# A change to a kernel

A Trainium2 kernel in Tile. Each change is traced through the code before it is run; then its result is given, and at the end why.

## The inputs

From the reference program:

~~~python
kernel_name = 'mk_adj_preln_d2_adj_512_32636e'
def setup_inputs(seed: int = 0):
    np.random.seed(seed)
    _w = jnp.asarray
    def _rec_inputs():
        import jax
        import jax.numpy as jnp
        _gk = jax.random.key(seed)
        x = 7.22e-05 + 1 * jax.random.normal(jax.random.fold_in(_gk, 1), (64, 256, 512), jnp.float32)
        _w = (1.0 + jnp.arange(256, dtype=jnp.float32)) ** -0.5
        _w = _w / _w.mean()
        _pij = jnp.clip(0.015625 * _w[:, None] * _w[None, :], 0.0, 1.0)
        _a = jax.random.uniform(jax.random.fold_in(_gk, 2), (256, 256)) < _pij
        _a = jnp.logical_or(_a, jnp.eye(256, dtype=bool))
        adj = _a.astype(jnp.int32)
        return x, adj
    x, adj = _rec_inputs()
    def _L0_gnn_setup():
        import jax, jax.numpy as jnp
        import numpy as np
        B, N, D = (8, 2048, 512)
        NEG_SLOPE = 0.2
        key = jax.random.key(seed)
        k1, k2, k3, k4, k5 = jax.random.split(key, 5)
        x = jax.random.normal(k1, (B, N, D), dtype=jnp.float32)
        adj = jax.random.randint(k2, (N, N), 0, 2, dtype=jnp.int32)
        adj = jnp.maximum(adj, jnp.eye(N, dtype=jnp.int32))
        W = jax.random.normal(k3, (D, D), dtype=jnp.float32) * (1.0 / np.sqrt(D))
        a_src = jax.random.normal(k4, (D,), dtype=jnp.float32) * (1.0 / np.sqrt(D))
        a_dst = jax.random.normal(k5, (D,), dtype=jnp.float32) * (1.0 / np.sqrt(D))
        return {'x': x, 'adj': adj, 'W': W, 'a_src': a_src, 'a_dst': a_dst}
    _L0_gnn_all = _L0_gnn_setup()
    _L0_gnn_in = {k: v for k, v in _L0_gnn_all.items() if k in ('W', 'a_src', 'a_dst', )}
    del _L0_gnn_all
    def _L1_gnn_setup():
        import jax, jax.numpy as jnp
        import numpy as np
        D_MODEL = 512
        NUM_HEADS = 8
        D_HEAD = D_MODEL // NUM_HEADS
        B, N = (4, 2048)
        key = jax.random.key(seed)
        ks = jax.random.split(key, 10)
        s = 1.0 / np.sqrt(D_MODEL)
        inp = {'h': jax.random.normal(ks[0], (B, N, D_MODEL), dtype=jnp.float32), 'adj': jax.random.randint(ks[1], (N, N), 0, 2, dtype=jnp.int32), 'Wq': jax.random.uniform(ks[2], (D_MODEL, D_MODEL), jnp.float32, -s, s), 'bq': jax.random.uniform(ks[3], (D_MODEL,), jnp.float32, -s, s), 'Wk': jax.random.uniform(ks[4], (D_MODEL, D_MODEL), jnp.float32, -s, s), 'bk': jax.random.uniform(ks[5], (D_MODEL,), jnp.float32, -s, s), 'Wv': jax.random.uniform(ks[6], (D_MODEL, D_MODEL), jnp.float32, -s, s), 'bv': jax.random.uniform(ks[7], (D_MODEL,), jnp.float32, -s, s), 'Wo': jax.random.uniform(ks[8], (D_MODEL, D_MODEL), jnp.float32, -s, s), 'bo': jax.random.uniform(ks[9], (D_MODEL,), jnp.float32, -s, s)}
        return inp
    _L1_gnn_all = _L1_gnn_setup()
    _L1_gnn_in = {k: v for k, v in _L1_gnn_all.items() if k in ('Wq', 'bq', 'Wk', 'bk', 'Wv', 'bv', 'Wo', 'bo', )}
    del _L1_gnn_all
    return {
        "x": x,
        "adj": adj,
        "L0_gnn_W": _L0_gnn_in["W"],
        "L0_gnn_a_src": _L0_gnn_in["a_src"],
        "L0_gnn_a_dst": _L0_gnn_in["a_dst"],
        "L1_gnn_Wq": _L1_gnn_in["Wq"],
        "L1_gnn_bq": _L1_gnn_in["bq"],
        "L1_gnn_Wk": _L1_gnn_in["Wk"],
        "L1_gnn_bk": _L1_gnn_in["bk"],
        "L1_gnn_Wv": _L1_gnn_in["Wv"],
        "L1_gnn_bv": _L1_gnn_in["bv"],
        "L1_gnn_Wo": _L1_gnn_in["Wo"],
        "L1_gnn_bo": _L1_gnn_in["bo"],
    }
~~~

## The kernel

This version passes the check below.

~~~python
from contextlib import ExitStack
from functools import partial
import concourse.bass as bass
import concourse.tile as tile
from concourse import mybir
from concourse.masks import make_identity
from concourse._compat import with_exitstack
F32 = mybir.dt.float32
I32 = mybir.dt.int32
AF = mybir.ActivationFunctionType
ALU = mybir.AluOpType
AX = mybir.AxisListType
PSUM = bass.MemoryType.PSUM
P = 128
HEADS = 8
NEG_SLOPE = 0.2
EPS = 1e-5
MASKED = -3.0e38
FLOOR = -1.0e30
GB = 1
@with_exitstack
def kernel_body(
    ctx: ExitStack,
    tc: tile.TileContext,
    x: bass.AP,
    adj: bass.AP,
    w: bass.AP,
    a_src: bass.AP,
    a_dst: bass.AP,
    wqT: bass.AP,
    bq: bass.AP,
    wkT: bass.AP,
    bk: bass.AP,
    wvT: bass.AP,
    bv: bass.AP,
    woT: bass.AP,
    bo: bass.AP,
    out: bass.AP,
):
    nc = tc.nc
    B, N, D = x.shape
    NC = N // P
    DC = D // P
    NT = GB * NC
    TOK = NT * P
    G = B // GB
    DH = D // HEADS
    SCALE = 1.0 / DH**0.5
    assert D == 512 and N == 256 and B % GB == 0 and DH == 64
    const = ctx.enter_context(tc.tile_pool(name="const", bufs=1))
    dram = ctx.enter_context(tc.tile_pool(name="dram", bufs=1, space=bass.MemoryType.DRAM))
    x_rows = x.rearrange("b n d -> (b n) d")
    out_rows = out.rearrange("b n d -> (b n) d")
    def load_w(src, name):
        t = const.tile([P, DC, D], F32, tag=name, name=name)
        nc.sync.dma_start(t, src.rearrange("(c p) e -> p c e", p=P))
        return t
    def load_row(src, name):
        t = const.tile([P, D], F32, tag=name, name=name)
        nc.gpsimd.dma_start(t, bass.AP(tensor=src.tensor, offset=src.offset, ap=[[0, P], [1, D]]))
        return t
    def load_col(src, name):
        t = const.tile([P, DC], F32, tag=name, name=name)
        nc.gpsimd.dma_start(t, src.rearrange("(c p) -> p c", p=P))
        return t
    ident = const.tile([P, P], F32, tag="ident", name="ident")
    make_identity(nc, ident)
    ones = const.tile([P, P], F32, tag="ones", name="ones")
    nc.gpsimd.memset(ones, 1.0)
    minus_half = const.tile([P, NT], F32, tag="minus_half", name="minus_half")
    nc.gpsimd.memset(minus_half, -0.5)
    w_sb = load_w(w, "w_sb")
    a_src_c = load_col(a_src, "a_src_c")
    a_dst_c = load_col(a_dst, "a_dst_c")
    adj_sb = const.tile([P, NC, N], I32, tag="adj_sb", name="adj_sb")
    nc.gpsimd.dma_start(adj_sb, adj.rearrange("(c p) m -> p c m", p=P))
    wq_sb = load_w(wqT, "wq_sb")
    wk_sb = load_w(wkT, "wk_sb")
    wv_sb = load_w(wvT, "wv_sb")
    wo_sb = load_w(woT, "wo_sb")
    bq_c = load_col(bq, "bq_c")
    bk_c = load_col(bk, "bk_c")
    bv_c = load_col(bv, "bv_c")
    bo_b = load_row(bo, "bo_b")
    bqs_c = const.tile([P, DC], F32, tag="bqs_c", name="bqs_c")
    nc.vector.tensor_scalar_mul(bqs_c, bq_c, SCALE)
    def norm_stats(xt, nm, small):
        mv = small.tile([P, NT, 2], F32, tag="mv", name=f"mv{nm}")
        for t in range(NT):
            st = small.tile([P, 6], F32, tag="st", name=f"st{nm}_{t}")
            nc.vector.bn_stats(st, xt[:, t, :])
            nc.vector.bn_aggr(mv[:, t, :], st)
        ve = small.tile([P, NT], F32, tag="ve", name=f"ve{nm}")
        nc.vector.tensor_scalar_add(ve, mv[:, :, 1], EPS)
        rstd = small.tile([P, NT], F32, tag="rstd", name=f"rstd{nm}")
        nc.gpsimd.tensor_tensor(rstd, ve, minus_half, op=ALU.pow)
        return mv, rstd
    def project_rows(dst, hT, w_t, t):
        for c in range(DC):
            nc.tensor.matmul(
                dst, hT[:, c, t * P : (t + 1) * P], w_t[:, c, :], start=(c == 0), stop=(c == DC - 1)
            )
    def project_T(dst, hT, w_t, e):
        for c in range(DC):
            nc.tensor.matmul(
                dst, w_t[:, c, e * P : (e + 1) * P], hT[:, c, :], start=(c == 0), stop=(c == DC - 1)
            )
    flag = const.tile([1, 1], I32, tag="flag", name="flag")
    def bounded():
        big = ctx_b.enter_context(tc.tile_pool(name="big", bufs=2))
        work = ctx_b.enter_context(tc.tile_pool(name="work", bufs=2))
        small = ctx_b.enter_context(tc.tile_pool(name="small", bufs=3))
        ps_mm = ctx_b.enter_context(tc.tile_pool(name="ps_mm", bufs=4, space=PSUM))
        ps_sc = ctx_b.enter_context(tc.tile_pool(name="ps_sc", bufs=2, space=PSUM))
        ps_av = ctx_b.enter_context(tc.tile_pool(name="ps_av", bufs=1, space=PSUM))
        def bank(shape, name):
            return ps_mm.tile(shape, F32, tag="mm", name=name)
        xts, qkv = {}, {}
        late = []
        def load_group(g):
            xt = big.tile([P, NT, D], F32, tag="x", name=f"x_{g}", bufs=6)
            src = x_rows[g * TOK : (g + 1) * TOK, :].rearrange("(t p) d -> p t d", p=P)
            for t in range(0, NT, 2):
                nc.sync.dma_start(xt[:, t : t + 2, :], src[:, t : t + 2, :])
            xts[g] = xt
        load_group(0)
        wT = work.tile([P, DC, D], F32, tag="wT", name="wT", bufs=1)
        for e in range(DC):
            pt = bank([P, D], f"pwT_{e}")
            for c in range(DC):
                nc.tensor.transpose(
                    pt[:, c * P : (c + 1) * P], w_sb[:, c, e * P : (e + 1) * P], ident
                )
            (nc.scalar.copy if e % 2 else nc.vector.tensor_copy)(wT[:, e, :], pt)
        wa = {}
        for nm, col in (("src", a_src_c), ("dst", a_dst_c)):
            pa = bank([P, D], f"pwa_{nm}")
            for e in range(DC):
                nc.tensor.matmul(
                    pa,
                    col[:, e : e + 1].to_broadcast([P, P]),
                    wT[:, e, :],
                    start=(e == 0),
                    stop=(e == DC - 1),
                )
            wa[nm] = const.tile([P, D], F32, tag=f"wa_{nm}", name=f"wa_{nm}")
            nc.vector.tensor_copy(wa[nm], pa)
        adj_f = work.tile([P, NC, N], F32, tag="eb", name="adj_f")
        nc.vector.tensor_scalar(adj_f, adj_sb, 0.0, None, op0=ALU.not_equal)
        maskT = const.tile([P, NC, N], F32, tag="maskT", name="maskT")
        pm = bank([P, NC, N], "pmask")
        for m in range(NC):
            for c in range(NC):
                nc.tensor.transpose(
                    pm[:, m, c * P : (c + 1) * P], adj_f[:, c, m * P : (m + 1) * P], ident
                )
        nc.scalar.copy(maskT, pm)
        def constants():
            pb = bank([P, D], "pbias")
            for c in range(DC):
                nc.tensor.matmul(
                    pb,
                    bv_c[:, c : c + 1].to_broadcast([P, P]),
                    wo_sb[:, c, :],
                    start=(c == 0),
                    stop=(c == DC - 1),
                )
            nc.vector.tensor_add(bo_b, pb, bo_b)
            yield 3.5
            ok = const.tile([P, 2 * DC + 5], F32, tag="ok", name="ok")
            diag = const.tile([P, P], F32, tag="diag", name="diag")
            nc.vector.memset(diag, 0.0)
            nc.vector.memset(diag[0:DH, 0:DH], 1.0)
            nc.vector.memset(diag[DH:P, DH:P], 1.0)
            rows = const.tile([P, 2 * DC], F32, tag="rows", name="rows")
            for j in range(2 * DC):
                w_t, e = (wq_sb, wk_sb)[j // DC], j % DC
                pg = bank([P, P], f"pgram_{j}")
                for c in range(DC):
                    wc = w_t[:, c, e * P : (e + 1) * P]
                    nc.tensor.matmul(pg, wc, wc, start=(c == 0), stop=(c == DC - 1))
                gm = work.tile([P, P], F32, tag="gram", name=f"gram_{j}")
                nc.vector.tensor_mul(gm, pg, diag)
                yield 1.0
                pg = bank([P, P], f"pgram2_{j}")
                nc.tensor.matmul(pg, gm, gm, start=True, stop=True)
                gm = work.tile([P, P], F32, tag="gram", name=f"gram2_{j}")
                nc.vector.tensor_copy(gm, pg)
                yield 0.3
                pg = bank([P, P], f"pgram4_{j}")
                nc.tensor.matmul(pg, gm, gm, start=True, stop=True)
                ab = work.tile([P, P], F32, tag="gabs", name=f"gabs_{j}", bufs=1)
                nc.scalar.activation(ab, pg, AF.Abs, accum_out=rows[:, j : j + 1])
                yield 0.3
            nc.vector.tensor_scalar(ok[:, 0 : 2 * DC], rows, 0.66, None, op0=ALU.is_le)
            junk = work.tile([P, D], F32, tag="junk", name="junk_b")
            sq = const.tile([P, 4], F32, tag="sq", name="sq")
            nc.vector.memset(sq, 0.0)
            for j, nm in enumerate(("src", "dst")):
                nc.vector.scalar_tensor_tensor(
                    junk, wa[nm], 1.0, wa[nm], op0=ALU.mult, op1=ALU.mult, accum_out=sq[:, j : j + 1]
                )
            for j, src in enumerate((bq, bk)):
                row = work.tile([1, D], F32, tag="brow", name=f"brow_{j}", bufs=1)
                nc.gpsimd.dma_start(row, src.rearrange("(o e) -> o e", o=1))
                nc.vector.scalar_tensor_tensor(
                    junk[0:1, :], row, 1.0, row, op0=ALU.mult, op1=ALU.mult,
                    accum_out=sq[0:1, 2 + j : 3 + j],
                )
            nc.vector.tensor_scalar(ok[:, 2 * DC : 2 * DC + 2], sq[:, 0:2], 1.95, None, op0=ALU.is_le)
            nc.vector.tensor_scalar(ok[:, 2 * DC + 2 : 2 * DC + 4], sq[:, 2:4], 1.0, None, op0=ALU.is_le)
            big_v = const.tile([P, 1], F32, tag="big_v", name="big_v")
            sqv = work.tile([P, D], F32, tag="junk", name="junk_v")
            svs = const.tile([P, DC], F32, tag="svs", name="svs")
            for c in range(DC):
                nc.vector.scalar_tensor_tensor(
                    sqv, wv_sb[:, c, :], 1.0, wv_sb[:, c, :], op0=ALU.mult, op1=ALU.mult,
                    accum_out=svs[:, c : c + 1],
                )
            nc.vector.tensor_reduce(big_v, svs, AX.X, ALU.add)
            nc.vector.tensor_scalar(
                ok[:, 2 * DC + 4 : 2 * DC + 5], big_v, 1.0e8, None, op0=ALU.is_le
            )
            okm = const.tile([P, 1], F32, tag="okm", name="okm")
            nc.vector.tensor_reduce(okm, ok, AX.X, ALU.min)
            yield 0.0
            pk = bank([1, 1], "pok")
            nc.tensor.matmul(pk, okm, ones[:, 0:1], start=True, stop=True)
            nc.vector.tensor_scalar(flag, pk, P - 0.5, None, op0=ALU.is_lt)
            yield 0.2
        def layer0(g):
            if g + 1 < G:
                load_group(g + 1)
            xt = xts[g]
            mv, rstd = norm_stats(xt, f"0_{g}", small)
            nmr = small.tile([P, NT], F32, tag="nmr", name=f"nmr_{g}")
            nc.vector.scalar_tensor_tensor(
                nmr, mv[:, :, 0], -1.0, rstd, op0=ALU.mult, op1=ALU.mult
            )
            yield 0.0
            h = big.tile([P, NT, D], F32, tag="h", name=f"h_{g}", bufs=2)
            es = small.tile([P, NT], F32, tag="es", name=f"es_{g}")
            ed = small.tile([P, NT], F32, tag="ed", name=f"ed_{g}")
            for t in range(NT):
                nc.scalar.activation(
                    h[:, t, :], xt[:, t, :], AF.Relu, bias=nmr[:, t : t + 1], scale=rstd[:, t : t + 1]
                )
                for dst, a in ((es, "src"), (ed, "dst")):
                    junk = work.tile([P, D], F32, tag="junk", name=f"junk_{g}_{t}")
                    nc.vector.scalar_tensor_tensor(
                        junk, h[:, t, :], 1.0, wa[a], op0=ALU.mult, op1=ALU.mult,
                        accum_out=dst[:, t : t + 1],
                    )
                if t % 2:
                    yield 0.0
            pe = bank([P, TOK], f"pe_{g}")
            for t in range(NT):
                nc.tensor.transpose(
                    pe[:, t * P : (t + 1) * P], es[:, t : t + 1].to_broadcast([P, P]), ident
                )
            xs = work.tile([P, 2, TOK], F32, tag="xs", name=f"xs_{g}")
            xd = small.tile([P, 2, NT], F32, tag="xd", name=f"xd_{g}")
            for j, slope in enumerate((1.0, NEG_SLOPE)):
                nc.scalar.activation(xd[:, j, :], ed, AF.Exp, scale=slope)
                nc.scalar.activation(xs[:, j, :], pe, AF.Exp, scale=slope)
            yield 0.25
            em, esum = {}, {}
            for b in range(GB):
                cols = slice(b * N, (b + 1) * N)
                eb = work.tile([P, NC, N], F32, tag="eb", name=f"eb_{g}_{b}")
                for m in range(NC):
                    t = b * NC + m
                    e1 = work.tile([P, N], F32, tag="e1", name=f"e1_{g}_{t}")
                    nc.vector.tensor_scalar_mul(e1, xs[:, 0, cols], xd[:, 0, t : t + 1])
                    nc.vector.scalar_tensor_tensor(
                        eb[:, m, :], xs[:, 1, cols], xd[:, 1, t : t + 1], e1, op0=ALU.mult, op1=ALU.max
                    )
                em[b] = work.tile([P, NC, N], F32, tag="em", name=f"em_{g}_{b}")
                nc.gpsimd.tensor_tensor(em[b], eb, maskT, op=ALU.mult)
                esum[b] = work.tile([P, N], F32, tag="esum", name=f"esum_{g}_{b}")
                nc.gpsimd.tensor_tensor(esum[b], em[b][:, 0, :], em[b][:, 1, :], op=ALU.add)
                yield 0.0
            uT = big.tile([P, DC, TOK], F32, tag="uT", name=f"uT_{g}", bufs=1)
            rs = work.tile([P, TOK], F32, tag="rs", name=f"rs_{g}", bufs=1)
            ps = bank([P, TOK], f"ps_{g}")
            for b in range(GB):
                nc.tensor.matmul(
                    ps[:, b * N : (b + 1) * N], ones, esum[b], start=True, stop=True
                )
            nc.vector.tensor_scalar_max(rs, ps, 1e-38)
            nc.vector.reciprocal(rs, rs)
            yield 0.45
            for b in range(GB):
                for dp in range(0, DC, 2):
                    pu = bank([P, 2, N], f"pu_{g}_{b}_{dp}")
                    for d in range(2):
                        for m in range(NC):
                            nc.tensor.matmul(
                                pu[:, d, :],
                                h[:, b * NC + m, (dp + d) * P : (dp + d + 1) * P],
                                em[b][:, m, :],
                                start=(m == 0),
                                stop=(m == NC - 1),
                            )
                    nc.vector.tensor_mul(
                        uT[:, dp : dp + 2, b * N : (b + 1) * N],
                        pu,
                        rs[:, b * N : (b + 1) * N]
                        .rearrange("p (o n) -> p o n", o=1)
                        .to_broadcast([P, 2, N]),
                    )
                    yield 1.7
            for t in range(NT):
                po = bank([P, D], f"po0_{g}_{t}")
                project_rows(po, uT, w_sb, t)
                nc.vector.tensor_add(xt[:, t, :], po, xt[:, t, :])
                yield 3.43
        def projections(g):
            xt = xts[g]
            mv, rstd = norm_stats(xt, f"1_{g}", small)
            yield 0.0
            hT = big.tile([P, DC, TOK], F32, tag="hT", name=f"hT_{g}", bufs=1)
            for t in range(NT):
                xn = work.tile([P, D], F32, tag="xn", name=f"xn_{g}_{t}")
                nc.vector.tensor_scalar(
                    xn, xt[:, t, :], mv[:, t, 0:1], rstd[:, t : t + 1],
                    op0=ALU.subtract, op1=ALU.mult,
                )
                yield 0.0
                pt = bank([P, DC, P], f"pt_{g}_{t}")
                for c in range(DC):
                    nc.tensor.transpose(pt[:, c, :], xn[:, c * P : (c + 1) * P], ident)
                nc.scalar.activation(hT[:, :, t * P : (t + 1) * P], pt, AF.Relu)
                nc.gpsimd.tensor_tensor(xt[:, t, :], xt[:, t, :], bo_b, op=ALU.add)
                yield 0.44
            qT = big.tile([P, DC, TOK], F32, tag="qT", name=f"qT_{g}")
            kT = big.tile([P, DC, TOK], F32, tag="kT", name=f"kT_{g}")
            v = big.tile([P, NT, D], F32, tag="v", name=f"v_{g}")
            qkv[g] = qT, kT, v
            for e in range(DC):
                pq = bank([P, TOK], f"pq_{g}_{e}")
                project_T(pq, hT, wq_sb, e)
                nc.scalar.activation(
                    qT[:, e, :], pq, AF.Identity, bias=bqs_c[:, e : e + 1], scale=SCALE
                )
                yield 1.72
                pk = bank([P, TOK], f"pk_{g}_{e}")
                project_T(pk, hT, wk_sb, e)
                nc.vector.tensor_scalar_add(kT[:, e, :], pk, bk_c[:, e : e + 1])
                yield 1.72
            for t in range(NT):
                pv = bank([P, D], f"pv_{g}_{t}")
                project_rows(pv, hT, wv_sb, t)
                nc.scalar.copy(v[:, t, :], pv)
                yield 3.43
        def attention(g):
            xt = xts.pop(g)
            qT, kT, v = qkv.pop(g)
            probs, banks, aTs = {}, {}, {}
            units = [(b, e) for b in range(GB) for e in range(DC)]
            def scores(b, e):
                ex = work.tile([P, 2, NC, N], F32, tag="ex", name=f"ex_{g}_{b}_{e}")
                psc = [
                    ps_sc.tile([P, NC, N], F32, tag="sc", name=f"psc_{g}_{b}_{e}_{r}")
                    for r in range(2)
                ]
                for m in range(NC):
                    for r in range(2):
                        rows = slice(r * DH, (r + 1) * DH)
                        nc.tensor.matmul(
                            psc[r][:, m, :],
                            kT[rows, e, b * N + m * P : b * N + (m + 1) * P],
                            qT[rows, e, b * N : (b + 1) * N],
                            start=True,
                            stop=True,
                        )
                for r in range(2):
                    nc.scalar.activation(ex[:, r, :, :], psc[r], AF.Exp)
                pm = work.tile([P, 2, NC, N], F32, tag="pm", name=f"pm_{g}_{b}_{e}")
                for r in range(2):
                    nc.vector.tensor_mul(pm[:, r, :, :], ex[:, r, :, :], maskT)
                sm = work.tile([P, 2, N], F32, tag="sm", name=f"sm_{g}_{b}_{e}")
                nc.gpsimd.tensor_tensor(sm, pm[:, :, 0, :], pm[:, :, 1, :], op=ALU.add)
                probs[b, e] = pm, sm
            def values(b, e):
                pm, sm = probs.pop((b, e))
                i = e % 2
                if i == 0:
                    banks[b] = [
                        ps_av.tile([P, 2, N], F32, tag=tag, name=f"{tag}_{g}_{b}_{e}")
                        for tag in ("pav", "psm")
                    ]
                pav, psm = banks[b]
                for m in range(NC):
                    for r in range(2):
                        h = 2 * e + r
                        nc.tensor.matmul(
                            pav[r * DH : (r + 1) * DH, i, :],
                            v[:, b * NC + m, h * DH : (h + 1) * DH],
                            pm[:, r, m, :],
                            start=(m == 0),
                            stop=(m == NC - 1),
                        )
                for r in range(2):
                    nc.tensor.matmul(
                        psm[r * DH : (r + 1) * DH, i, :],
                        ones[:, 0:DH],
                        sm[:, r, :],
                        start=True,
                        stop=True,
                    )
                if i == 0:
                    return
                if e == 1:
                    aTs[b] = work.tile([P, DC, N], F32, tag="aT", name=f"aT_{g}_{b}")
                rc = work.tile([P, 2, N], F32, tag="rc", name=f"rc_{g}_{b}_{e}")
                nc.vector.reciprocal(rc, psm)
                nc.vector.tensor_mul(aTs[b][:, e - 1 : e + 1, :], pav, rc)
            def finish(t):
                b, c = divmod(t, NC)
                po = bank([P, D], f"po1_{g}_{t}")
                project_rows(po, aTs[b], wo_sb, c)
                nc.vector.tensor_add(xt[:, t, :], po, xt[:, t, :])
                row = (g * NT + t) * P
                nc.sync.dma_start(out_rows[row : row + P, :], xt[:, t, :])
            for n, unit in enumerate(units):
                scores(*unit)
                yield 0.9
                if late:
                    late.pop(0)()
                    yield 1.3 if n == 0 else 3.43
                if n:
                    values(*units[n - 1])
                    yield 1.3
            late.append(partial(values, *units[-1]))
            late.extend(partial(finish, t) for t in range(NT))
        stages = [
            [layer0, 11.5, 0.0],
            [projections, 21.5, 1.1],
            [attention, 15.7, 2.2],
        ]
        state = [dict(g=0, gen=None, done=0.0) for _ in stages]
        side = constants()
        while any(s["g"] < G for s in state):
            keys = []
            for k, s in enumerate(state):
                if s["g"] < G and (k == 0 or state[k - 1]["g"] > s["g"]):
                    keys.append((s["g"] + s["done"] / stages[k][1] + stages[k][2], k))
            _, k = min(keys)
            s = state[k]
            if s["gen"] is None:
                s["gen"], s["done"] = stages[k][0](s["g"]), 0.0
            cost = next(s["gen"], None)
            if cost is None:
                s["g"], s["gen"], s["done"] = s["g"] + 1, None, 0.0
            else:
                s["done"] += cost
            if k == 0 and side is not None and state[0]["g"] > 0:
                if next(side, None) is None:
                    side = None
        assert side is None
        for do in late:
            do()
    def general():
        big = ctx_g.enter_context(tc.tile_pool(name="gbig", bufs=1))
        work = ctx_g.enter_context(tc.tile_pool(name="gwork", bufs=2))
        small = ctx_g.enter_context(tc.tile_pool(name="gsmall", bufs=2))
        ps_mm = ctx_g.enter_context(tc.tile_pool(name="gps_mm", bufs=2, space=PSUM))
        ps_tr = ctx_g.enter_context(tc.tile_pool(name="gps_tr", bufs=2, space=PSUM))
        ps_sc = ctx_g.enter_context(tc.tile_pool(name="gps_sc", bufs=2, space=PSUM))
        a_src_b = big.tile([P, D], F32, tag="a_src_b", name="a_src_b")
        a_dst_b = big.tile([P, D], F32, tag="a_dst_b", name="a_dst_b")
        for t, src in ((a_src_b, a_src), (a_dst_b, a_dst)):
            nc.gpsimd.dma_start(
                t, bass.AP(tensor=src.tensor, offset=src.offset, ap=[[0, P], [1, D]])
            )
        mbias = big.tile([P, NC, N], F32, tag="mbias", name="mbias")
        nc.vector.tensor_scalar(mbias, adj_sb, 0.0, MASKED, op0=ALU.is_equal, op1=ALU.mult)
        def normed_T(xt, nm):
            mv, rstd = norm_stats(xt, nm, small)
            hT = big.tile([P, DC, TOK], F32, tag="ghT", name=f"ghT{nm}")
            for t in range(NT):
                xn = work.tile([P, D], F32, tag="gxn", name=f"gxn{nm}_{t}")
                nc.vector.tensor_scalar(
                    xn, xt[:, t, :], mv[:, t, 0:1], rstd[:, t : t + 1],
                    op0=ALU.subtract, op1=ALU.mult,
                )
                pt = ps_tr.tile([P, DC, P], F32, tag="gtr", name=f"gpt{nm}_{t}")
                for c in range(DC):
                    nc.tensor.transpose(pt[:, c, :], xn[:, c * P : (c + 1) * P], ident)
                nc.scalar.activation(hT[:, :, t * P : (t + 1) * P], pt, AF.Relu)
            return hT
        def numerators(z, nm, floor):
            nmx = small.tile([P, 1], F32, tag="gnmx", name=f"gnmx{nm}")
            nc.vector.tensor_reduce(nmx, z, AX.X, ALU.max)
            nc.vector.tensor_scalar(nmx, nmx, FLOOR, -1.0, op0=ALU.max, op1=ALU.mult)
            pr = work.tile([P, N], F32, tag="gpr", name=f"gpr{nm}")
            sm = small.tile([P, 1], F32, tag="gsm", name=f"gsm{nm}")
            nc.scalar.activation(pr, z, AF.Exp, bias=nmx, accum_out=sm)
            if floor:
                nc.vector.tensor_scalar_max(sm, sm, floor)
            rc = small.tile([P, 1], F32, tag="grc", name=f"grc{nm}")
            nc.vector.reciprocal(rc, sm)
            pp = ps_tr.tile([P, NC, P], F32, tag="gtr", name=f"gpp{nm}")
            for m in range(NC):
                nc.tensor.transpose(pp[:, m, :], pr[:, m * P : (m + 1) * P], ident)
            pT = work.tile([P, NC, P], F32, tag="gpT", name=f"gpT{nm}")
            nc.vector.tensor_copy(pT, pp)
            return pT, rc
        with tc.For_i(0, G * TOK, TOK) as at:
            xt = big.tile([P, NT, D], F32, tag="gx", name="gx")
            nc.sync.dma_start(
                xt, x_rows[bass.ds(at, TOK), :].rearrange("(t p) d -> p t d", p=P)
            )
            hT = normed_T(xt, "0")
            wh = big.tile([P, NT, D], F32, tag="gwh", name="gwh")
            es = small.tile([P, NT], F32, tag="ges", name="ges")
            ed = small.tile([P, NT], F32, tag="ged", name="ged")
            for t in range(NT):
                pw = ps_mm.tile([P, D], F32, tag="gmm", name=f"gpw_{t}")
                project_rows(pw, hT, w_sb, t)
                nc.scalar.copy(wh[:, t, :], pw)
                for dst, a in ((ed, a_dst_b), (es, a_src_b)):
                    junk = work.tile([P, D], F32, tag="gjunk", name=f"gjunk_{t}")
                    nc.vector.scalar_tensor_tensor(
                        junk, wh[:, t, :], 1.0, a, op0=ALU.mult, op1=ALU.mult,
                        accum_out=dst[:, t : t + 1],
                    )
            for b in range(GB):
                per = ps_tr.tile([P, N], F32, tag="gtr", name=f"gper_{b}")
                for c in range(NC):
                    t = b * NC + c
                    nc.tensor.transpose(
                        per[:, c * P : (c + 1) * P], ed[:, t : t + 1].to_broadcast([P, P]), ident
                    )
                for c in range(NC):
                    t = b * NC + c
                    z = work.tile([P, N], F32, tag="gz", name=f"gz_{t}")
                    nc.vector.scalar_tensor_tensor(
                        z, per, es[:, t : t + 1], mbias[:, c, :], op0=ALU.add, op1=ALU.add
                    )
                    nc.vector.scalar_tensor_tensor(z, z, NEG_SLOPE, z, op0=ALU.mult, op1=ALU.max)
                    pT, rc = numerators(z, f"0_{t}", 1e-30)
                    po = ps_mm.tile([P, D], F32, tag="gmm", name=f"gpo0_{t}")
                    for m in range(NC):
                        nc.tensor.matmul(
                            po, pT[:, m, :], wh[:, b * NC + m, :], start=(m == 0), stop=(m == NC - 1)
                        )
                    nc.vector.scalar_tensor_tensor(
                        xt[:, t, :], po, rc, xt[:, t, :], op0=ALU.mult, op1=ALU.add
                    )
            hT = normed_T(xt, "1")
            qT = big.tile([P, DC, TOK], F32, tag="gqT", name="gqT")
            kT = big.tile([P, DC, TOK], F32, tag="gkT", name="gkT")
            v = big.tile([P, NT, D], F32, tag="gv", name="gv")
            for e in range(DC):
                pq = ps_mm.tile([P, TOK], F32, tag="gmm", name=f"gpq_{e}")
                project_T(pq, hT, wq_sb, e)
                nc.scalar.activation(
                    qT[:, e, :], pq, AF.Identity, bias=bqs_c[:, e : e + 1], scale=SCALE
                )
                pk = ps_mm.tile([P, TOK], F32, tag="gmm", name=f"gpk_{e}")
                project_T(pk, hT, wk_sb, e)
                nc.vector.tensor_scalar_add(kT[:, e, :], pk, bk_c[:, e : e + 1])
            for t in range(NT):
                pv = ps_mm.tile([P, D], F32, tag="gmm", name=f"gpv_{t}")
                project_rows(pv, hT, wv_sb, t)
                nc.scalar.copy(v[:, t, :], pv)
            for t in range(NT):
                b, c = divmod(t, NC)
                nc.vector.tensor_add(xt[:, t, :], xt[:, t, :], bo_b)
                av = work.tile([P, D], F32, tag="gav", name=f"gav_{t}")
                for h in range(HEADS):
                    e, r = divmod(h, 2)
                    rows = slice(r * DH, (r + 1) * DH)
                    psc = ps_sc.tile([P, N], F32, tag="gsc", name=f"gpsc_{t}_{h}")
                    nc.tensor.matmul(
                        psc,
                        qT[rows, e, t * P : (t + 1) * P],
                        kT[rows, e, b * N : (b + 1) * N],
                        start=True,
                        stop=True,
                    )
                    z = work.tile([P, N], F32, tag="gz", name=f"gz1_{t}_{h}")
                    nc.vector.tensor_add(z, psc, mbias[:, c, :])
                    pT, rc = numerators(z, f"1_{t}_{h}", None)
                    pav = ps_sc.tile([P, DH], F32, tag="gav", name=f"gpav_{t}_{h}")
                    for m in range(NC):
                        nc.tensor.matmul(
                            pav,
                            pT[:, m, :],
                            v[:, b * NC + m, h * DH : (h + 1) * DH],
                            start=(m == 0),
                            stop=(m == NC - 1),
                        )
                    nc.vector.tensor_scalar_mul(av[:, h * DH : (h + 1) * DH], pav, rc)
                pa = ps_tr.tile([P, DC, P], F32, tag="gtr", name=f"gpa_{t}")
                for c in range(DC):
                    nc.tensor.transpose(pa[:, c, :], av[:, c * P : (c + 1) * P], ident)
                aT = work.tile([P, DC, P], F32, tag="gaT", name=f"gaT_{t}")
                nc.scalar.copy(aT, pa)
                po = ps_mm.tile([P, D], F32, tag="gmm", name=f"gpo1_{t}")
                project_rows(po, aT, wo_sb, 0)
                nc.vector.tensor_add(xt[:, t, :], po, xt[:, t, :])
            nc.sync.dma_start(
                out_rows[bass.ds(at, TOK), :].rearrange("(t p) d -> p t d", p=P), xt
            )
    with ExitStack() as ctx_b:
        with tc.manual_schedule(engines={mybir.EngineType.PE}):
            bounded()
    flag_dram = dram.tile([1, 1], I32, tag="flag_dram", name="flag_dram")
    nc.sync.dma_start(flag_dram, flag)
    unproven = nc.values_load(flag_dram[0:1, 0:1], min_val=0, max_val=1)
    with tc.If(unproven > 0):
        with ExitStack() as ctx_g:
            general()
_INS = [
    "x", "adj", "L0_gnn_W", "L0_gnn_a_src", "L0_gnn_a_dst", "L1_gnn_Wq", "L1_gnn_bq", "L1_gnn_Wk",
    "L1_gnn_bk", "L1_gnn_Wv", "L1_gnn_bv", "L1_gnn_Wo", "L1_gnn_bo",
]
_TRANSPOSED = {"L1_gnn_Wq", "L1_gnn_Wk", "L1_gnn_Wv", "L1_gnn_Wo"}
def kernel(**inputs):
    import numpy as _np
    import concourse.bacc as _bacc
    import concourse.tile as _tile
    from concourse import mybir as _mybir
    from concourse.bass_utils import run_bass_kernel_spmd as _run
    nc = _bacc.Bacc("TRN2", target_bir_lowering=False, num_devices=1)
    arrays, args = {}, []
    for name in _INS:
        a = _np.asarray(inputs[name])
        a = _np.ascontiguousarray(a.T if name in _TRANSPOSED else a)
        arrays[f"in_{name}_dram"] = a
        args.append(nc.dram_tensor(f"in_{name}_dram", a.shape, _mybir.dt.from_np(a.dtype), kind="ExternalInput").ap())
    shape = _np.asarray(inputs["x"]).shape
    args.append(nc.dram_tensor("out_0_dram", shape, _mybir.dt.float32, kind="ExternalOutput").ap())
    with _tile.TileContext(nc) as tc:
        kernel_body(tc, *args)
    r = _run(nc, [arrays], core_ids=[0])
    return r.results[0]["out_0_dram"]
~~~

## The check

Each version is built for the chip and then run in the instruction-level simulator with its race detector on. The run must end, and the outputs must be finite and agree with the reference within bounds. A version can fail by a data race, a semaphore race, a deadlock, NaN or inf, wrong values, a read of memory that it has not written, or a refusal by the build. The simulator fills memory that was never written with NaN and refuses most reads of bytes that still belong to an earlier tile. Tile gives a tile its slot at its first write; tiles of one tag take their slots in the order in which the code first writes them, while other ready work may be reordered; a deadlock over slots is found when the kernel is built.

## Change 1, to the kernel above

~~~diff
--- before.py
+++ after.py
@@ -18,6 +18,7 @@
 MASKED = -3.0e38
 FLOOR = -1.0e30
 GB = 1
+Q = 32
 @with_exitstack
 def kernel_body(
     ctx: ExitStack,
@@ -67,6 +68,10 @@
     make_identity(nc, ident)
     ones = const.tile([P, P], F32, tag="ones", name="ones")
     nc.gpsimd.memset(ones, 1.0)
+    half = const.tile([P, 2, Q], F32, tag="half", name="half")
+    nc.gpsimd.memset(half, 0.0)
+    for r in range(2):
+        nc.gpsimd.memset(half[:, r, r * (Q // 2) : (r + 1) * (Q // 2)], 1.0)
     minus_half = const.tile([P, NT], F32, tag="minus_half", name="minus_half")
     nc.gpsimd.memset(minus_half, -0.5)
     w_sb = load_w(w, "w_sb")
@@ -112,26 +117,26 @@
         small = ctx_b.enter_context(tc.tile_pool(name="small", bufs=3))
         ps_mm = ctx_b.enter_context(tc.tile_pool(name="ps_mm", bufs=4, space=PSUM))
         ps_sc = ctx_b.enter_context(tc.tile_pool(name="ps_sc", bufs=2, space=PSUM))
-        ps_av = ctx_b.enter_context(tc.tile_pool(name="ps_av", bufs=1, space=PSUM))
+        ps_av = ctx_b.enter_context(tc.tile_pool(name="ps_av", bufs=2, space=PSUM))
         def bank(shape, name):
             return ps_mm.tile(shape, F32, tag="mm", name=name)
         xts, qkv = {}, {}
         late = []
         def load_group(g):
-            xt = big.tile([P, NT, D], F32, tag="x", name=f"x_{g}", bufs=6)
+            xt = big.tile([P, NT, D], F32, tag="x", name=f"x_{g}", bufs=7)
             src = x_rows[g * TOK : (g + 1) * TOK, :].rearrange("(t p) d -> p t d", p=P)
             for t in range(0, NT, 2):
                 nc.sync.dma_start(xt[:, t : t + 2, :], src[:, t : t + 2, :])
             xts[g] = xt
         load_group(0)
-        wT = work.tile([P, DC, D], F32, tag="wT", name="wT", bufs=1)
+        wT = [big.tile([P, 2, D], F32, tag="uT", name=f"wT_{i}") for i in range(2)]
         for e in range(DC):
             pt = bank([P, D], f"pwT_{e}")
             for c in range(DC):
                 nc.tensor.transpose(
                     pt[:, c * P : (c + 1) * P], w_sb[:, c, e * P : (e + 1) * P], ident
                 )
-            (nc.scalar.copy if e % 2 else nc.vector.tensor_copy)(wT[:, e, :], pt)
+            (nc.scalar.copy if e % 2 else nc.vector.tensor_copy)(wT[e // 2][:, e % 2, :], pt)
         wa = {}
         for nm, col in (("src", a_src_c), ("dst", a_dst_c)):
             pa = bank([P, D], f"pwa_{nm}")
@@ -139,7 +144,7 @@
                 nc.tensor.matmul(
                     pa,
                     col[:, e : e + 1].to_broadcast([P, P]),
-                    wT[:, e, :],
+                    wT[e // 2][:, e % 2, :],
                     start=(e == 0),
                     stop=(e == DC - 1),
                 )
@@ -193,7 +198,7 @@
                 nc.scalar.activation(ab, pg, AF.Abs, accum_out=rows[:, j : j + 1])
                 yield 0.3
             nc.vector.tensor_scalar(ok[:, 0 : 2 * DC], rows, 0.66, None, op0=ALU.is_le)
-            junk = work.tile([P, D], F32, tag="junk", name="junk_b")
+            junk = work.tile([P, D], F32, tag="junk", name="junk_b", bufs=1)
             sq = const.tile([P, 4], F32, tag="sq", name="sq")
             nc.vector.memset(sq, 0.0)
             for j, nm in enumerate(("src", "dst")):
@@ -210,7 +215,7 @@
             nc.vector.tensor_scalar(ok[:, 2 * DC : 2 * DC + 2], sq[:, 0:2], 1.95, None, op0=ALU.is_le)
             nc.vector.tensor_scalar(ok[:, 2 * DC + 2 : 2 * DC + 4], sq[:, 2:4], 1.0, None, op0=ALU.is_le)
             big_v = const.tile([P, 1], F32, tag="big_v", name="big_v")
-            sqv = work.tile([P, D], F32, tag="junk", name="junk_v")
+            sqv = work.tile([P, D], F32, tag="junk", name="junk_v", bufs=1)
             svs = const.tile([P, DC], F32, tag="svs", name="svs")
             for c in range(DC):
                 nc.vector.scalar_tensor_tensor(
@@ -228,7 +233,8 @@
             nc.tensor.matmul(pk, okm, ones[:, 0:1], start=True, stop=True)
             nc.vector.tensor_scalar(flag, pk, P - 0.5, None, op0=ALU.is_lt)
             yield 0.2
-        def layer0(g):
+        nodes, edges, norms = {}, {}, {}
+        def normalize0(g):
             if g + 1 < G:
                 load_group(g + 1)
             xt = xts[g]
@@ -237,8 +243,8 @@
             nc.vector.scalar_tensor_tensor(
                 nmr, mv[:, :, 0], -1.0, rstd, op0=ALU.mult, op1=ALU.mult
             )
-            yield 0.0
-            h = big.tile([P, NT, D], F32, tag="h", name=f"h_{g}", bufs=2)
+            yield 1.0
+            h = big.tile([P, NT, D], F32, tag="h", name=f"h_{g}", bufs=3)
             es = small.tile([P, NT], F32, tag="es", name=f"es_{g}")
             ed = small.tile([P, NT], F32, tag="ed", name=f"ed_{g}")
             for t in range(NT):
@@ -246,13 +252,15 @@
                     h[:, t, :], xt[:, t, :], AF.Relu, bias=nmr[:, t : t + 1], scale=rstd[:, t : t + 1]
                 )
                 for dst, a in ((es, "src"), (ed, "dst")):
-                    junk = work.tile([P, D], F32, tag="junk", name=f"junk_{g}_{t}")
+                    junk = work.tile([P, D], F32, tag="junk", name=f"junk_{g}_{t}", bufs=1)
                     nc.vector.scalar_tensor_tensor(
                         junk, h[:, t, :], 1.0, wa[a], op0=ALU.mult, op1=ALU.mult,
                         accum_out=dst[:, t : t + 1],
                     )
-                if t % 2:
-                    yield 0.0
+                yield 1.0
+            nodes[g] = h, es, ed
+        def weights0(g):
+            h, es, ed = nodes[g]
             pe = bank([P, TOK], f"pe_{g}")
             for t in range(NT):
                 nc.tensor.transpose(
@@ -263,7 +271,7 @@
             for j, slope in enumerate((1.0, NEG_SLOPE)):
                 nc.scalar.activation(xd[:, j, :], ed, AF.Exp, scale=slope)
                 nc.scalar.activation(xs[:, j, :], pe, AF.Exp, scale=slope)
-            yield 0.25
+            yield 1.0
             em, esum = {}, {}
             for b in range(GB):
                 cols = slice(b * N, (b + 1) * N)
@@ -275,21 +283,17 @@
                     nc.vector.scalar_tensor_tensor(
                         eb[:, m, :], xs[:, 1, cols], xd[:, 1, t : t + 1], e1, op0=ALU.mult, op1=ALU.max
                     )
-                em[b] = work.tile([P, NC, N], F32, tag="em", name=f"em_{g}_{b}")
+                em[b] = work.tile([P, NC, N], F32, tag="em", name=f"em_{g}_{b}", bufs=3)
                 nc.gpsimd.tensor_tensor(em[b], eb, maskT, op=ALU.mult)
-                esum[b] = work.tile([P, N], F32, tag="esum", name=f"esum_{g}_{b}")
+                esum[b] = work.tile([P, N], F32, tag="esum", name=f"esum_{g}_{b}", bufs=3)
                 nc.gpsimd.tensor_tensor(esum[b], em[b][:, 0, :], em[b][:, 1, :], op=ALU.add)
-                yield 0.0
-            uT = big.tile([P, DC, TOK], F32, tag="uT", name=f"uT_{g}", bufs=1)
-            rs = work.tile([P, TOK], F32, tag="rs", name=f"rs_{g}", bufs=1)
-            ps = bank([P, TOK], f"ps_{g}")
-            for b in range(GB):
-                nc.tensor.matmul(
-                    ps[:, b * N : (b + 1) * N], ones, esum[b], start=True, stop=True
-                )
-            nc.vector.tensor_scalar_max(rs, ps, 1e-38)
-            nc.vector.reciprocal(rs, rs)
-            yield 0.45
+                yield 1.0
+            edges[g] = em, esum
+        def aggregate0(g):
+            xt = xts[g]
+            h = nodes.pop(g)[0]
+            em, esum = edges.pop(g)
+            uT = big.tile([P, DC, TOK], F32, tag="uT", name=f"uT_{g}")
             for b in range(GB):
                 for dp in range(0, DC, 2):
                     pu = bank([P, 2, N], f"pu_{g}_{b}_{dp}")
@@ -302,36 +306,49 @@
                                 start=(m == 0),
                                 stop=(m == NC - 1),
                             )
-                    nc.vector.tensor_mul(
-                        uT[:, dp : dp + 2, b * N : (b + 1) * N],
-                        pu,
-                        rs[:, b * N : (b + 1) * N]
-                        .rearrange("p (o n) -> p o n", o=1)
-                        .to_broadcast([P, 2, N]),
-                    )
-                    yield 1.7
+                    nc.scalar.copy(uT[:, dp : dp + 2, b * N : (b + 1) * N], pu)
+                    yield 1.72
+            rs = small.tile([P, NT], F32, tag="rs", name=f"rs_{g}")
+            ps = bank([P, NT], f"ps_{g}")
+            for t in range(NT):
+                b, c = divmod(t, NC)
+                nc.tensor.matmul(
+                    ps[:, t : t + 1],
+                    esum[b][:, c * P : (c + 1) * P],
+                    ones[:, 0:1],
+                    start=True,
+                    stop=True,
+                )
+            nc.vector.tensor_scalar_max(rs, ps, 1e-38)
+            nc.vector.reciprocal(rs, rs)
+            yield 0.45
             for t in range(NT):
                 po = bank([P, D], f"po0_{g}_{t}")
                 project_rows(po, uT, w_sb, t)
-                nc.vector.tensor_add(xt[:, t, :], po, xt[:, t, :])
+                nc.vector.scalar_tensor_tensor(
+                    xt[:, t, :], po, rs[:, t : t + 1], xt[:, t, :], op0=ALU.mult, op1=ALU.add
+                )
                 yield 3.43
-        def projections(g):
+        def normalize1(g):
             xt = xts[g]
             mv, rstd = norm_stats(xt, f"1_{g}", small)
-            yield 0.0
-            hT = big.tile([P, DC, TOK], F32, tag="hT", name=f"hT_{g}", bufs=1)
-            for t in range(NT):
-                xn = work.tile([P, D], F32, tag="xn", name=f"xn_{g}_{t}")
+            yield 1.0
+            norms[g] = big.tile([P, NT, D], F32, tag="xn", name=f"xn_{g}")
+            for t in range(NT):
                 nc.vector.tensor_scalar(
-                    xn, xt[:, t, :], mv[:, t, 0:1], rstd[:, t : t + 1],
+                    norms[g][:, t, :], xt[:, t, :], mv[:, t, 0:1], rstd[:, t : t + 1],
                     op0=ALU.subtract, op1=ALU.mult,
                 )
-                yield 0.0
+                nc.gpsimd.tensor_tensor(xt[:, t, :], xt[:, t, :], bo_b, op=ALU.add)
+            yield 1.0
+        def projections(g):
+            xn = norms.pop(g)
+            hT = big.tile([P, DC, TOK], F32, tag="hT", name=f"hT_{g}")
+            for t in range(NT):
                 pt = bank([P, DC, P], f"pt_{g}_{t}")
                 for c in range(DC):
-                    nc.tensor.transpose(pt[:, c, :], xn[:, c * P : (c + 1) * P], ident)
+                    nc.tensor.transpose(pt[:, c, :], xn[:, t, c * P : (c + 1) * P], ident)
                 nc.scalar.activation(hT[:, :, t * P : (t + 1) * P], pt, AF.Relu)
-                nc.gpsimd.tensor_tensor(xt[:, t, :], xt[:, t, :], bo_b, op=ALU.add)
                 yield 0.44
             qT = big.tile([P, DC, TOK], F32, tag="qT", name=f"qT_{g}")
             kT = big.tile([P, DC, TOK], F32, tag="kT", name=f"kT_{g}")
@@ -379,18 +396,15 @@
                 pm = work.tile([P, 2, NC, N], F32, tag="pm", name=f"pm_{g}_{b}_{e}")
                 for r in range(2):
                     nc.vector.tensor_mul(pm[:, r, :, :], ex[:, r, :, :], maskT)
-                sm = work.tile([P, 2, N], F32, tag="sm", name=f"sm_{g}_{b}_{e}")
+                sm = work.tile([P, 2, N], F32, tag="sm", name=f"sm_{g}_{b}_{e}", bufs=6)
                 nc.gpsimd.tensor_tensor(sm, pm[:, :, 0, :], pm[:, :, 1, :], op=ALU.add)
                 probs[b, e] = pm, sm
             def values(b, e):
-                pm, sm = probs.pop((b, e))
+                pm, sm = probs[b, e]
                 i = e % 2
                 if i == 0:
-                    banks[b] = [
-                        ps_av.tile([P, 2, N], F32, tag=tag, name=f"{tag}_{g}_{b}_{e}")
-                        for tag in ("pav", "psm")
-                    ]
-                pav, psm = banks[b]
+                    banks[b, e // 2] = ps_av.tile([P, 2, N], F32, tag="pav", name=f"pav_{g}_{b}_{e}")
+                pav = banks[b, e // 2]
                 for m in range(NC):
                     for r in range(2):
                         h = 2 * e + r
@@ -401,21 +415,36 @@
                             start=(m == 0),
                             stop=(m == NC - 1),
                         )
+            def sums(b):
+                psm = bank([P, N], f"psm_{g}_{b}")
                 for r in range(2):
-                    nc.tensor.matmul(
-                        psm[r * DH : (r + 1) * DH, i, :],
-                        ones[:, 0:DH],
-                        sm[:, r, :],
-                        start=True,
-                        stop=True,
-                    )
-                if i == 0:
-                    return
-                if e == 1:
-                    aTs[b] = work.tile([P, DC, N], F32, tag="aT", name=f"aT_{g}_{b}")
-                rc = work.tile([P, 2, N], F32, tag="rc", name=f"rc_{g}_{b}_{e}")
+                    for e in range(DC):
+                        nc.tensor.matmul(
+                            psm[e * Q : (e + 1) * Q, :],
+                            half[:, r, :],
+                            probs[b, e][1][:, r, :],
+                            start=(r == 0),
+                            stop=(r == 1),
+                        )
+                rc = work.tile([P, N], F32, tag="rc", name=f"rc_{g}_{b}")
                 nc.vector.reciprocal(rc, psm)
-                nc.vector.tensor_mul(aTs[b][:, e - 1 : e + 1, :], pav, rc)
+                rb = work.tile([P, DC, N], F32, tag="rb", name=f"rb_{g}_{b}", bufs=1)
+                for e in range(DC):
+                    for r in range(2):
+                        src = rc[e * Q + r * (Q // 2) : e * Q + r * (Q // 2) + 1, :]
+                        nc.sync.dma_start(
+                            rb[r * DH : (r + 1) * DH, e, :],
+                            bass.AP(
+                                tensor=src.tensor,
+                                offset=src.offset,
+                                ap=[src.ap[0], [0, DH], [1, N]],
+                            ),
+                        )
+                aT = aTs[b] = work.tile([P, DC, N], F32, tag="aT", name=f"aT_{g}_{b}")
+                for p in range(2):
+                    nc.vector.tensor_mul(
+                        aT[:, 2 * p : 2 * p + 2, :], banks[b, p], rb[:, 2 * p : 2 * p + 2, :]
+                    )
             def finish(t):
                 b, c = divmod(t, NC)
                 po = bank([P, D], f"po1_{g}_{t}")
@@ -432,12 +461,15 @@
                 if n:
                     values(*units[n - 1])
                     yield 1.3
-            late.append(partial(values, *units[-1]))
+            late.append(lambda: (sums(0), values(*units[-1])))
             late.extend(partial(finish, t) for t in range(NT))
         stages = [
-            [layer0, 11.5, 0.0],
-            [projections, 21.5, 1.1],
-            [attention, 15.7, 2.2],
+            (normalize0, 1.0 + NT, 0.6, 0.0),
+            (weights0, 1.0 + GB, 0.4, 0.9),
+            (aggregate0, 10.8, 1.0, 1.6),
+            (normalize1, 2.0, 0.1, 2.75),
+            (projections, 21.5, 1.0, 3.1),
+            (attention, 14.0, 1.0, 4.2),
         ]
         state = [dict(g=0, gen=None, done=0.0) for _ in stages]
         side = constants()
@@ -445,7 +477,7 @@
             keys = []
             for k, s in enumerate(state):
                 if s["g"] < G and (k == 0 or state[k - 1]["g"] > s["g"]):
-                    keys.append((s["g"] + s["done"] / stages[k][1] + stages[k][2], k))
+                    keys.append((s["g"] + s["done"] / stages[k][1] * stages[k][2] + stages[k][3], k))
             _, k = min(keys)
             s = state[k]
             if s["gen"] is None:
@@ -455,7 +487,7 @@
                 s["g"], s["gen"], s["done"] = s["g"] + 1, None, 0.0
             else:
                 s["done"] += cost
-            if k == 0 and side is not None and state[0]["g"] > 0:
+            if k >= 2 and side is not None:
                 if next(side, None) is None:
                     side = None
         assert side is None
~~~

### Trace

**Step 1. The diff, in order.**
- `Q = 32`, and a `half` tile [P,2,32] in `const`, filled by GpSimd memsets.
- `ps_av` goes to bufs=2. `x` goes from 6 to 7 slots. `wT` becomes two [P,2,D] tiles under tag `uT`, which now has 2 slots.
- `junk` goes to 1 slot in `layer0` and `constants`.
- `layer0` is split into `normalize0`, `weights0` and `aggregate0`, joined by `nodes` and `edges`. `h`, `em` and `esum` get 3 slots.
- Row sums come out per token into `ps` [P,NT], and scaling by `rs` moves to the final add.
- `normalize1` is split from `projections`, with `xn` in `big` and `hT` at 2 slots.
- `sm` gets 6 slots. `psm` leaves `ps_av`, and a new `sums(b)` builds it in an `mm` bank. Its reciprocal goes by DMA into `rb`, and `aT` is formed there.
- The late entry becomes `lambda: (sums(0), values(*units[-1]))`.
- The stage table has six rows, and `side` advances when `k >= 2`.

**Step 2. PSUM banks.** `ps_mm` takes 4 and `ps_sc` takes 2. `ps_av` has one tag, `pav`, with 2 slots of 2*256*4 = 2048 bytes. The sum is 8, the number of banks in the chip.

**Step 3. SBUF bytes, small tiles rounded to 32.**
- `const`: five weights 40960, `adj_sb`, `bo_b`, `wa_src`, `wa_dst`, `maskT` 10240, `ident`, `ones`, `diag` 1536, `half` 256, about fifteen small tiles 480; about 53472.
- `big`: `x` 28672, `uT` 8192, `h` 12288, `xn` 8192, `hT` 8192, q/k/v 24576; 90112.
- `work`: `eb` 4096, `junk` 2048, `gram` 1024, `gabs` 512, `brow` 2048, `xs` 4096, `e1` 2048, `em` 6144, `esum` 3072, `ex` 8192, `pm` 8192, `sm` 12288, `rc` 2048, `rb` 4096, `aT` 8192; 68096.
- `small`: nine tags of 96; 864.

The total is 212544. The Trainium skill's SBUF page gives about 208 KiB usable. It fits by a few hundred bytes on this count, with little to spare.

**Step 4. `wT` under tag `uT`.** Does `uT_0` ever wait on something behind it? Both `wT` tiles are last read by the `pwa_` matmuls, emitted before any stage begins. PE reaches `uT_0` only after those, so the slots come free.

**Step 5. The `x` slots.** `x_j` is loaded when `normalize0(j-1)` starts, at key j-1. It needs `x_{j-7}`, finished inside `attention(j-6)`. At that moment the attention key (j-6)+4.2+done/14 must be at least j-1, so done is at least 11.2. The accumulated costs run 0.9, 2.2, 3.1, 6.53, 7.83, 8.73, 12.16, and 12.16 comes after `finish(1)`. The release is therefore already in the program.

**Step 6. The `qT` slots.** `pq` of `projections(g+2)` is emitted at key g+5.14, while `scores(3)` of group g comes at g+5.16. `qT_{g+2}` thus waits on a read that lies later on PE. Only one `mm` bank is held meanwhile, the next `pq`/`pk` step comes at g+5.22, and ACT's ready Exp may go ahead of the blocked copy. No cycle forms.

**Step 7. `bo_b`.** Is the sum in place before `normalize1` adds it? The first step of `aggregate0(0)` has k=2 and advances `side`, which emits `nc.vector.tensor_add(bo_b, pb, bo_b)`. `normalize1(0)` has key 2.75 and follows.

**Step 8. Row sums in layer 0.** `ps[:, t]` is `esum` columns transposed against ones, a per-token total. The scaling is per output row, and `project_rows` is linear, so `po * rs + xt` equals the earlier form. Each `ps` column is a group of one matmul; the second start clears bits, not data.

**Step 9. The sums matmuls.** `half[:, r, :]` has 32 columns, and outputs start at partitions 0, 32, 64, 96. By the skill's PSUM page the first matmul of a group clears bits only in the quadrants it writes. The four open groups sit in four quadrants, so r=1 adds as intended. Rows 0–15 of a quadrant hold head 2e and rows 16–31 hold head 2e+1. All 128 rows are written before `reciprocal(rc, psm)`.

**Step 10. The `rb` DMAs.** The source is one partition with steps [0,64],[1,256]; the destination is 64 partitions of 256. Element counts match, and the source repeats while the destination names each element once. Whether the builder objects to a 3-D source against a 2-D target is not printed. `rb` is filled for all e and both r.

**Step 11. The order of `sums` and the last `values`.** Who writes each half of `banks[b, 1]` before `sums` reads it? For GB=1 the units are e=0..3. Within the loop:
- n=1 calls `values(0,0)`: new `banks[0,0]`, half i=0.
- n=2 calls `values(0,1)`: `banks[0,0]`, half i=1.
- n=3 calls `values(0,2)`: new `banks[0,1]`, half i=0.
- e=3 is left for the late entry.

The entry is `late.append(lambda: (sums(0), values(*units[-1])))`. A Python tuple evaluates left to right, so `sums(0)` traces all its instructions first. Its closing loop runs p=0, then p=1:
`nc.vector.tensor_mul(aT[:, 2 * p : 2 * p + 2, :], banks[b, p], rb[...])`.
For p=1 the operand is the whole [P,2,N] of `banks[0,1]`. Half i=1 has had no write; its only writer is `values(0,3)`, traced afterwards.

**Step 12. Can dependency tracking rescue that order?** Dependencies are taken from the order of the trace. The multiply has no earlier write of half 1 to wait for, and the matmuls of `values(0,3)` become writers that wait for this reader. No schedule puts them first. For g=0 `pav_0_0_0` and `pav_0_0_2` take the two slots on first use, so half 1 of the second bank is either untouched PSUM or, were the slot to have had an earlier owner, another tile's bytes.

**Step 13. Remaining place.** `sm` needs 5 live tiles at `sums` and has 6. `pm` of unit 3 is freed by the late `values` before `scores(1)` of the next group; both slots suffice.

**Step 14. Weighing.** The certain fault is the p=1 multiply in the first `sums(0)`, reading the e=3 half of `pav` before any matmul has written it. It is met on every schedule, first for group 0. NaN would follow from the same read, but the unwritten read comes first. A build refusal over the tight SBUF sum or the 3-D DMA source remains a lesser possibility. The forecast is a read of never-written memory.

Verdict before the run: it reads memory that it has not written, or goes out of bounds (chance of passing: 3 in 100).

### Result

The version read memory that it had not written, or went out of bounds.

~~~text
RuntimeError: Attempt to read data for psum tensor pav_0_0_2_882 (id: 84) accessed memory that's partially uninitialized
~~~

## Trying a fix

Step 11 found this fault: `pav_0_0_2` in the message is `banks[0, 1]` of group 0, its last half unwritten at the p=1 multiply. The `late.append` tuple must run `values` before `sums`; both multiplies then have their writers, and both banks stay in use.

~~~diff
--- before.py
+++ after.py
@@ -462,5 +462,5 @@
                     values(*units[n - 1])
                     yield 1.3
-            late.append(lambda: (sums(0), values(*units[-1])))
+            late.append(lambda: (values(*units[-1]), sums(0)))
             late.extend(partial(finish, t) for t in range(NT))
         stages = [
~~~

`values(0, 3)` now writes half 1 of the second `pav` before `sums(0)` reads the whole tile, and the multiply waits for those matmuls. No tile is added: `sm` still has at most 5 of 6 live, and `pm` of unit 3 is released before `scores(1)` of the next group. The failed run shows that the version builds. A race around the `rb` DMAs or a wrong value further on, hidden so far, is the remaining risk; a pass is likely. Chance of passing: 88 in 100.

The patched version passed the check.

The run confirms the order: the fault is cured, though the patched version was not run on a chip. "must run `values` before `sums`" is too strong, since only the multiplies had to follow `values`. The swap also puts the sum matmuls, on whose results the `rb` DMAs depend, behind the last `values` on PE, which the fault did not require. Moving just the multiplies behind `values` would remove the fault too.

## Why change 1 failed

Tile takes dependencies from the traced order, so a read waits only for writers traced before it; a writer traced later waits for the read instead. In the original kernel the multiply stood after the matmuls inside `values`, which protected it.

A chip would be harmed (not run): per the Trainium skill's PSUM page, nothing resets PSUM data within a process, so the multiply would take old contents into `aT[:, 3, :]`, which `project_rows` carries into the output.

The trace in hindsight. The forecast was right. Step 11 decided it by setting the tuple's order against the sole writer of half i=1, and step 12 closed the escape through scheduling. The 212544-byte sum, the 11.2 and 12.16 thresholds and the g+5.14 against g+5.16 keys recount.

Step 6 let ACT's ready Exp pass the blocked copy, which the check's rule that other ready work may be reordered allows; a deadlock over slots would have stopped the build. Step 12 left open untouched PSUM or another tile's bytes; the message says uninitialized. That a program ran settles the two build doubts, the tight SBUF sum and the 3-D DMA source in step 10. The patched version keeps those allocations and that DMA, and passes.

To carry over. When a consumer of a tile is moved into a deferred or reordered call, list which call writes each slice that it reads and confirm that all of those writes are traced before the read.
